# A change to a kernel

A Trainium2 kernel in Tile for eight cores. Each change is traced through the code before it is run; then its result is given, and at the end why.

## The inputs

From the reference program:

~~~python
kernel_name = 'mk_hybrid_d1_jaxref_r8_1381dd'
~~~

The reference program's inputs, by name, type and shape, before any split over the cores:

~~~text
L0_attn_a_x: bfloat16 [8, 512, 128]
L0_attn_a_attn_circuit_params: bfloat16 [16, 8]
L0_attn_a_ffn_circuit_params: bfloat16 [16]
L0_attn_a_w1: bfloat16 [512, 16]
L0_attn_a_b1: bfloat16 [512]
L0_attn_a_w2: bfloat16 [128, 512]
L0_attn_a_b2: bfloat16 [128]
L0_attn_a_gamma1: bfloat16 [128]
L0_attn_a_beta1: bfloat16 [128]
L0_attn_a_gamma2: bfloat16 [128]
L0_attn_a_beta2: bfloat16 [128]
L0_attn_b_wq: bfloat16 [128, 128]
L0_attn_b_wk: bfloat16 [128, 128]
L0_attn_b_wv: bfloat16 [128, 128]
L0_attn_b_wo: bfloat16 [128, 128]
L0_attn_b_rf: bfloat16 [32, 8]
L0_ffn_Wr: bfloat16 [8, 128]
L0_ffn_W1: bfloat16 [8, 128, 512]
L0_ffn_W2: bfloat16 [8, 512, 128]
~~~

## The kernel

This version passes the check below. Parts that the changes do not touch are left out, as marked.

~~~python
import math
import concourse.bass as bass
import concourse.tile as tile
from concourse import mybir
from concourse.kernels.custom_comms.mesh import tile_mesh_allgather_device
F32 = mybir.dt.float32
BF16 = mybir.dt.bfloat16
F16 = mybir.dt.float16
U32 = mybir.dt.uint32
ALU = mybir.AluOpType
ACT = mybir.ActivationFunctionType
AX = mybir.AxisListType
GROUPS = [list(range(8))]
MAGIC = 12582912.0
PI = math.pi
TWO_PI = 2.0 * math.pi
EPS = 1e-5
SIN_2PI = 6.283184
HALF_PI = 1.570796
def input_shard_spec():
    return {"L0_attn_a_x": (("core_a", "core_b", "hbm"), None, None)}
def kernel(tc, ins, outs):
# ... lines 23 to 31 left out
    ):
        def T(shape, dt, name):
            return cst.tile(shape, dt, name=name)
        def bank(tag, name, dt=F32):
            return ps.tile([128, 512 if dt == F32 else 1024], dt, tag=tag, name=name, bufs={"u": 3, "d": 3, "k": 2}[tag])
# ... lines 37 to 46 left out
        def bcast(name):
            t = T([128, 128], BF16, name)
            nc.sync.dma_start(out=t[:], in_=ins[pa + name][:].unsqueeze(0).to_broadcast([128, 128]))
            return t
# ... lines 51 to 73 left out
        nid = T([128, 128], F16, "nid")
        cneg = T([128, 128], BF16, "cneg")
# ... lines 76 to 81 left out
        q0 = [T([128, 2, 17], F32, f"q0{h}") for h in range(2)]
        q1 = [T([128, 2, 17], F32, f"q1{h}") for h in range(2)]
# ... lines 84 to 93 left out
        bm8b = T([128, 16], BF16, "bm8b")
# ... lines 95 to 99 left out
        def consts_route():
            g.iota(iota8[:], pattern=[[1, 8]], base=0, channel_multiplier=0, allow_small_or_imprecise_dtypes=True)
            g.affine_select(out=sut[:], in_=ones[:], compare_op=ALU.is_gt, fill=0.0, base=0, pattern=[[1, 128]], channel_multiplier=-1)
            g.affine_select(out=sui[:], in_=ones[:], compare_op=ALU.is_ge, fill=0.0, base=0, pattern=[[1, 128]], channel_multiplier=-1)
            yield
            g.iota(thr[:], pattern=[[1024, 9]], base=0, channel_multiplier=0, allow_small_or_imprecise_dtypes=True)
            g.memset(ones64[:], 1.0)
            yield
# ... lines 108 to 152 left out
        wT = T([128, 4, 128], BF16, "wT")
        Wp = [T([128, 512], BF16, f"Wp{i}") for i in range(2)]
# ... lines 155 to 191 left out
        def ln(xin, o, tag, mul=1.0):
            mv, rs = yield from ln_stats(xin, tag, mul)
            for t in range(2):
                v.tensor_scalar(out=o[:, t], in0=xin[:, t], scalar1=mv[:, t, 0:1], scalar2=rs[:, t:t + 1], op0=ALU.subtract, op1=ALU.mult)
        def frac(u, o, n, tag):
            t1 = T([128, 2, n], F32, "ca" + tag)
            v.tensor_scalar(out=t1[:], in0=u, scalar1=0.25, scalar2=MAGIC, op0=ALU.add, op1=ALU.add)
            v.scalar_tensor_tensor(out=o, in0=t1[:], scalar=MAGIC, in1=u, op0=ALU.subtract, op1=ALU.subtract)
        def transpose2(src, h, name):
            p = bank("d", "pt" + name, BF16)
            for t in range(2):
                pe.transpose(p[:, t * 128:(t + 1) * 128], src[:, t], ident[:])
            yield
            o = T([128, 256], BF16, "xT" + name)
            v.tensor_copy(o[:], p[:, 0:256])
            return o
        def stage_a(h):
            u = T([128, 2, 128], F32, f"u{h}")
            yield from ln(x[h], u, f"0{h}", TWO_PI * TWO_PI)
            aa = T([128, 2, 128], F32, f"aa{h}")
            frac(u[:], aa[:], 128, f"a{h}")
            aag = aa[:].rearrange("p t (h k) -> p (t h) k", k=8)
            s.activation(d0[h][:, :, 1:8], aag[:, :, 1:8], ACT.Sin, bias=halfpi[:], scale=-SIN_2PI)
            s.activation(d1[h][:, :, 0:1], aag[:, :, 0:1], ACT.Sin, bias=halfpi[:], scale=-SIN_2PI)
            yield
            ao = T([128, 2, 128], F32, f"ao{h}")
            v.tensor_tensor_scan(ao[:].rearrange("p a b -> p (a b)"), d0[h][:].rearrange("p a b -> p (a b)"),
                                 d1[h][:].rearrange("p a b -> p (a b)"), 0.0, op0=ALU.mult, op1=ALU.add)
            z = T([128, 2, 128], F32, f"z{h}")
            v.scalar_tensor_tensor(out=z[:], in0=u[:], scalar=TWO_PI, in1=ao[:], op0=ALU.mult, op1=ALU.add)
            mv, rs = yield from ln_stats(z, f"1{h}")
            uq = T([128, 2, 16], F32, f"uq{h}")
            for t in range(2):
                v.scalar_tensor_tensor(out=uq[:, t], in0=z[:, t, 0:16], scalar=mv[:, t, 0:1], in1=g1q[:], op0=ALU.subtract, op1=ALU.mult)
            for t in range(2):
                v.scalar_tensor_tensor(out=uq[:, t], in0=uq[:, t], scalar=rs[:, t:t + 1], in1=be1q[:], op0=ALU.mult, op1=ALU.add)
            qa = T([128, 2, 16], F32, f"qa{h}")
            frac(uq[:], qa[:], 16, f"q{h}")
            s.activation(q0[h][:, :, 1:16], qa[:, :, 1:16], ACT.Sin, bias=halfpi[:], scale=-SIN_2PI)
            s.activation(q1[h][:, :, 0:1], qa[:, :, 0:1], ACT.Sin, bias=halfpi[:], scale=-SIN_2PI)
            nmr = T([128, 2], F32, f"nmr{h}")
            v.scalar_tensor_tensor(out=nmr[:], in0=mv[:, :, 0], scalar=-1.0, in1=rs[:], op0=ALU.mult, op1=ALU.mult)
            yield
            qq = T([128, 2, 17], BF16, f"qq{h}")
            v.tensor_tensor_scan(qq[:].rearrange("p a b -> p (a b)"), q0[h][:].rearrange("p a b -> p (a b)"),
                                 q1[h][:].rearrange("p a b -> p (a b)"), 0.0, op0=ALU.mult, op1=ALU.add)
            pq = bank("d", f"pq{h}", BF16)
            for t in range(2):
                pe.transpose(pq[0:17, t * 128:(t + 1) * 128], qq[:, t], ident[:])
# ... lines 241 to 243 left out
            for t in range(2):
                s.activation(x1n[:, t], z[:, t], ACT.Identity, bias=nmr[:, t:t + 1], scale=rs[:, t:t + 1])
            x1 = T([128, 2, 128], F32, f"x1{h}")
            g.tensor_tensor(out=x1[:], in0=x1n[:], in1=g1[:].unsqueeze(1).to_broadcast([128, 2, 128]), op=ALU.mult)
            yield
            ph = [bank("u", f"ph{h}{k}") for k in range(2)]
            for j in range(4):
                pe.matmul(ph[j // 2][:, j % 2 * 256:j % 2 * 256 + 256], w1T[:, j], qT[:], start=True, stop=True)
            g.tensor_tensor(out=x1[:], in0=x1[:], in1=be1b[:].unsqueeze(1).to_broadcast([128, 2, 128]), op=ALU.add)
            hT = T([128, 4, 256], BF16, f"hT{h}")
            for k in range(2):
                s.activation(hT[:, 2 * k:2 * k + 2].rearrange("p a b -> p (a b)"), ph[k][:], ACT.Relu)
            yield
            pf = bank("d", f"pf{h}")
            for j in range(4):
                for t in range(2):
                    pe.matmul(pf[:, t * 128:(t + 1) * 128], hT[:, j, t * 128:(t + 1) * 128], w2T[:, j], start=j + t == 0, stop=j == 3, skip_group_check=True)
            y2 = T([128, 2, 128], F32, f"y2{h}")
            v.tensor_add(y2[:], x1[:], pf[:, 0:256].rearrange("p (a b) -> p a b", a=2))
            xa = T([128, 2, 128], F32, f"xa{h}")
            mv, rs = yield from ln_stats(y2, f"2{h}")
            for t in range(2):
                v.scalar_tensor_tensor(out=xa[:, t], in0=y2[:, t], scalar=mv[:, t, 0:1], in1=g2[:], op0=ALU.subtract, op1=ALU.mult)
            for t in range(2):
                v.scalar_tensor_tensor(out=xa[:, t], in0=xa[:, t], scalar=rs[:, t:t + 1], in1=bx[h][:, t], op0=ALU.mult, op1=ALU.add)
            return xa
        class Moe:
            pass
        def moe_begin(tag):
            m = Moe()
            m.tag = tag
            m.xT = [None, None]
            m.mx = T([128, 4, 8], F32, "mx" + tag)
            m.mi = T([128, 4, 8], U32, "mi" + tag)
            m.oh = T([128, 4, 2, 8], F32, "oh" + tag)
            m.cnt = T([128, 4, 8], BF16, "cnt" + tag)
            m.wc = None
            m.hs = {}
            m.units = [(h, e) for h in range(2) for e in range(8)]
            m.nup = m.ndown = 0
            m.pend = []
            return m
        def moe_front(m, h, xin):
            tag = f"{m.tag}{h}"
            xm = T([128, 2, 128], BF16, "xm" + tag)
            yield from ln(xin, xm, "m" + tag)
            yield
            m.xT[h] = yield from transpose2(xm, h, "m" + tag)
            pl = bank("d", "pl" + tag)
            for t in range(2):
                pe.matmul(pl[:, t * 8:(t + 1) * 8], m.xT[h][:, t * 128:(t + 1) * 128], wrT[:], start=True, stop=True)
            yield
            sl = slice(2 * h, 2 * h + 2)
            lg = T([128, 2, 8], F32, "lg" + tag)
            v.tensor_copy(lg[:].rearrange("p a b -> p (a b)"), pl[:, 0:16])
            for t in range(2):
                v.max(m.mx[:, 2 * h + t], lg[:, t])
            for t in range(2):
                v.max_index(m.mi[:, 2 * h + t], m.mx[:, 2 * h + t], lg[:, t])
            v.tensor_tensor(out=m.oh[:, sl], in0=iota8[:].unsqueeze(1).unsqueeze(1).to_broadcast([128, 2, 2, 8]),
                            in1=m.mi[:, sl, 0:2].unsqueeze(3).to_broadcast([128, 2, 2, 8]), op=ALU.is_equal)
            v.tensor_tensor(out=m.cnt[:, sl], in0=m.oh[:, sl, 0], in1=m.oh[:, sl, 1], op=ALU.add)
            yield
        def moe_route(m):
            tag = m.tag
            pc = bank("d", "pc" + tag)
            for t in range(4):
                pe.matmul(pc[:, 0:8], ones[:], m.cnt[:, t], start=t == 0, stop=t == 3)
            mine = T([128, 8], F32, "mine" + tag)
            v.tensor_copy(mine[:], pc[:, 0:8])
            every = T([128, 8, 8], F32, "every" + tag)
            tile_mesh_allgather_device(tc, every[:], mine[:], "R p f -> S p R f", replica_groups=GROUPS)
            yield
            pp = bank("d", "pp" + tag)
            ppv = pp[:, 0:32].rearrange("p (a b) -> p a b", a=4)
            mm = [(3, 0, 4, sut)]
            for t1 in range(3):
                mm.append((t1, 0, t1 + 1, sut))
                mm.append((t1, t1 + 1, 4, sui))
            for i, (t1, lo, hi, mat) in enumerate(mm):
                pe.matmul(ppv[:, lo:hi], mat[:], m.cnt[:, t1:t1 + 1].to_broadcast([128, hi - lo, 8]), start=i == 0, stop=i == len(mm) - 1, skip_group_check=True)
            dl = T([128, 4], F32, "dl" + tag)
            v.tensor_sub(dl[:], m.mx[:, :, 0], m.mx[:, :, 1])
            th = T([128, 4], F32, "th" + tag)
            s.activation(th[:], dl[:], ACT.Tanh, scale=0.5)
            w = T([128, 4, 2], F32, "w" + tag)
            g.tensor_scalar(out=w[:, :, 0], in0=th[:], scalar1=0.5, scalar2=0.5, op0=ALU.mult, op1=ALU.add)
            g.tensor_scalar(out=w[:, :, 1], in0=th[:], scalar1=-0.5, scalar2=0.5, op0=ALU.mult, op1=ALU.add)
            yield
            cx = T([128, 72], F32, "cx" + tag)
            ev = T([128, 8, 8], F32, "ev" + tag)
            v.memset(cx[:, 0:1], 0.0)
            v.tensor_copy(ev[:], every[:].rearrange("p r e -> p e r"))
            v.tensor_tensor_scan(cx[:, 1:65], ones64[:], ev[:].rearrange("p e r -> p (e r)"), 0.0, op0=ALU.mult, op1=ALU.add)
            base = cx[:].rearrange("p (e r) -> p e r", r=8)[:, 0:8, bass.ds(pid, 1)].rearrange("p e r -> p r e")
            pos = T([128, 4, 8], F32, "pos" + tag)
            v.tensor_tensor(out=pos[:], in0=ppv, in1=base.to_broadcast([128, 4, 8]), op=ALU.add)
            pm = T([128, 4, 2, 8], F32, "pm" + tag)
            v.tensor_tensor(out=pm[:], in0=m.oh[:], in1=pos[:].unsqueeze(2).to_broadcast([128, 4, 2, 8]), op=ALU.mult)
            pk = T([128, 4, 2], F32, "pk" + tag)
            v.tensor_reduce(pk[:], pm[:], axis=AX.X, op=ALU.add)
            ge = T([128, 8, 9], F32, "ge" + tag)
            v.tensor_tensor(out=ge[:], in0=pk[:].rearrange("p a b -> p (a b)").unsqueeze(2).to_broadcast([128, 8, 9]),
                            in1=thr[:].unsqueeze(1).to_broadcast([128, 8, 9]), op=ALU.is_ge)
            dd = T([128, 8, 8], F32, "dd" + tag)
            v.tensor_sub(dd[:], ge[:, :, 0:8], ge[:, :, 1:9])
            v.tensor_mul(dd[:], dd[:], w[:].rearrange("p a b -> p (a b)").unsqueeze(2).to_broadcast([128, 8, 8]))
            wc = T([128, 4, 8], F32, "wc" + tag)
            ddv = dd[:].rearrange("p (a k) e -> p a k e", k=2)
            v.tensor_add(wc[:], ddv[:, :, 0], ddv[:, :, 1])
            m.wc = wc
            yield
        def up(m):
            i = m.nup
            m.nup += 1
            h, e = m.units[i]
            w1v = W1[:, e].rearrange("d (p j) -> d p j", j=4)
            ht = hbp.tile([128, 4, 256], BF16, tag="h", name=f"h{e}{h}" + m.tag)
            for k in range(2):
                ph = bank("u", f"pe{e}{h}{k}" + m.tag)
                for j in range(2):
                    pe.matmul(ph[:, j * 256:(j + 1) * 256], w1v[:, :, 2 * k + j], m.xT[h][:], start=True, stop=True)
                s.activation(ht[:, 2 * k:2 * k + 2].rearrange("p a b -> p (a b)"), ph[:], ACT.Gelu)
            m.hs[i] = ht
        def down(m, tag="d", ts=(0, 1)):
# ... lines 369 to 371 left out
            if ts[0] == 0:
                po = bank(tag, f"po{e}{h}" + m.tag)
            else:
                po = bank(tag, f"po{e}{h}x" + m.tag)
            for t in ts:
                for j in range(4):
                    pe.matmul(po[:, t * 128:(t + 1) * 128], ht[:, j, t * 128:(t + 1) * 128], W2[:, e, j], start=j == 0, stop=j == 3)
            m.pend.append((i, po, ts))
            m.ndown += 1
        def combine(m, xa, res=None):
            i, po, ts = m.pend.pop(0)
            h, e = m.units[i]
            for t in ts:
                o = xa[h][:, t]
                if res is not None and e == 7:
                    o = res[h][:, t]
                v.scalar_tensor_tensor(out=o, in0=po[:, t * 128:(t + 1) * 128], scalar=m.wc[:, 2 * h + t, e:e + 1], in1=xa[h][:, t], op0=ALU.mult, op1=ALU.add)
        vv = [None, None]
        kf = [None, None]
        qf = [None, None]
        sc = [None, None]
        xTb = [None, None]
        def round_sub(pu, k, t1):
            v.tensor_scalar(out=t1[:, k * 512:(k + 1) * 512], in0=pu[k][:], scalar1=MAGIC, scalar2=MAGIC, op0=ALU.add, op1=ALU.subtract)
        def features(pu, o, tag):
            t1 = T([128, 1024], F16, "f1" + tag)
            for k in range(2):
                round_sub(pu, k, t1)
            yield
            for k in range(2):
                pe.matmul(pu[k][:], nid[:], t1[:, k * 512:(k + 1) * 512], start=False, stop=True, skip_group_check=True)
            yield
            sh = T([128, 1024], BF16, "sh" + tag)
            for k in range(2):
                c = slice(k * 512, (k + 1) * 512)
                s.activation(sh[:, c], pu[k][:], ACT.Sin, scale=PI)
                s.activation(o[:, 1, c], pu[k][:], ACT.Sin, scale=SIN_2PI)
                v.tensor_mul(o[:, 0, c], sh[:, c], sh[:, c])
            yield
        def b_norms(h, xa):
            tag = f"b{h}"
            xb = T([128, 2, 128], BF16, "xb" + tag)
            yield from ln(xa, xb, tag)
            yield
            xT = yield from transpose2(xb, h, tag)
            xTb[h] = xT
            yield
        def b_scales(h):
            tag = f"b{h}"
            xT = xTb[h]
            pqk = bank("d", "pqk" + tag)
            for i in range(2):
                pe.matmul(pqk[:, i * 256:(i + 1) * 256], wT[:, i], xT[:], start=True, stop=True)
            yield
            sq = T([128, 2, 256], F16, "sq" + tag)
            s.activation(sq[:].rearrange("p a b -> p (a b)"), pqk[:], ACT.Square)
            yield
            pn = bank("d", "pnn" + tag)
            for t in range(2):
                for i in range(2):
                    o = (t * 2 + i) * 16
                    pe.matmul(pn[:, o:o + 16], sq[:, i, t * 128:(t + 1) * 128], bm8b[:], start=True, stop=True)
                pe.matmul(pn[:, 128 + t * 128:256 + t * 128], xT[:, t * 128:(t + 1) * 128], wT[:, 2], start=True, stop=True)
            yield
            th = T([128, 64], F32, "bth" + tag)
            s.activation(th[:], pn[:, 0:64], ACT.Tanh, scale=1.0 / 32.0)
            a = T([128, 64], F32, "bea" + tag)
            b = T([128, 64], F32, "beb" + tag)
            e = g if h else v
            e.tensor_scalar(out=b[:], in0=th[:], scalar1=1.0, scalar2=None, op0=ALU.add)
            e.tensor_scalar(out=a[:], in0=th[:], scalar1=-1.0, scalar2=1.0, op0=ALU.mult, op1=ALU.add)
            v.reciprocal(b[:], b[:])
            t = T([128, 2, 2, 16], F32, "sc" + tag)
            tf = t[:].rearrange("p t i h -> p (t i h)")
            e.tensor_tensor(out=a[:], in0=a[:], in1=b[:], op=ALU.mult)
            if h:
                yield
                for k in range(3):
                    g.tensor_tensor(out=tf if k == 2 else a[:], in0=a[:], in1=a[:], op=ALU.mult)
            else:
                yield
                for k in range(3):
                    s.activation(tf if k == 2 else a[:], a[:], ACT.Square)
            iq = T([128, 2, 16], F32, "iq" + tag)
            g.tensor_scalar(out=iq[:], in0=t[:, :, 0], scalar1=1e6, scalar2=1e-30, op0=ALU.mult, op1=ALU.max)
            v.reciprocal(iq[:], iq[:])
            iqs[h] = iq
            vv[h] = T([128, 2, 16, 8], F32, "vv" + tag)
            v.tensor_copy(vv[h][:].rearrange("p t h d -> p (t h d)"), pn[:, 128:384])
            sc[h] = t
            yield
        def b_keys(h):
            xT = xTb[h]
            pu = [bank("u" if h else "k", f"puk{h}{t}") for t in range(2)]
            for t in range(2):
                pe.matmul(pu[t][:], xT[:, t * 128:(t + 1) * 128], Wp[1][:], start=True, stop=True, skip_group_check=True)
            yield
            kf[h] = T([128, 2, 1024], BF16, f"kf{h}")
            yield from features(pu, kf[h], f"k{h}")
        def b_queries(h):
            xT = xTb[h]
            pu = [bank("u", f"puq{h}{k}") for k in range(2)]
            for gg in range(4):
                pe.matmul(pu[gg // 2][:, gg % 2 * 256:gg % 2 * 256 + 256], Wp[0][:, gg * 128:(gg + 1) * 128], xT[:], start=gg % 2 == 0, stop=True, skip_group_check=True)
            yield
            qf[h] = T([128, 2, 1024], BF16, f"qf{h}")
            yield from features(pu, qf[h], f"q{h}")
        vp = [None, None]
        iqs = [None, None]
        def b_vp(h):
            t = T([128, 2, 16, 9], BF16, f"vp{h}")
            v.tensor_tensor(out=t[:, :, :, 0:8], in0=vv[h][:], in1=sc[h][:, :, 1].unsqueeze(3).to_broadcast([128, 2, 16, 8]), op=ALU.mult)
            v.tensor_copy(t[:, :, :, 8], sc[h][:, :, 1])
            vp[h] = t
        kv = T([128, 2, 4, 4, 9], BF16, "kv")
        pkv = [None]
        def b_kv_half(h):
            if h == 0:
                pkv[0] = bank("k", "pkv")
            p = pkv[0]
            for t in range(2):
                for c in range(2):
                    for gg in range(4):
                        o = (c * 4 + gg) * 36
                        rhs = vp[h][:, t, gg * 4:(gg + 1) * 4].rearrange("p a b -> p (a b)")
                        pe.matmul(p[:, o:o + 36], kf[h][:, c, t * 512 + gg * 128:t * 512 + (gg + 1) * 128], rhs,
                                  start=h + t + c + gg == 0, stop=h + t == 2, skip_group_check=True)
                pe.matmul(p[:, 0:144], cneg[:], vp[h][:, t].rearrange("p a b -> p (a b)"), start=False, stop=False, skip_group_check=True)
        def b_kv():
            for c in range(2):
                v.tensor_tensor(out=kv[:, c], in0=pkv[0][:, c * 144:(c + 1) * 144].rearrange("p (a h e) -> p a h e", a=4, h=4),
                                in1=kvm[:, c].unsqueeze(1).unsqueeze(3).to_broadcast([128, 4, 4, 9]), op=ALU.mult)
        def b_out(h, xa):
            pn = bank("d", f"pnum{h}")
            for t in range(2):
                pe.matmul(pn[:, t * 144:(t + 1) * 144], cneg[:], kv[:, 0].rearrange("p g a b -> p (g a b)"), start=t == 0, stop=False, skip_group_check=True)
                for gg in range(4):
                    o = pn[:, t * 144 + gg * 36:t * 144 + (gg + 1) * 36]
                    sl = slice(gg * 256 + t * 128, gg * 256 + (t + 1) * 128)
                    kc = kv[:, 0, gg].rearrange("p a b -> p (a b)")
                    ks = kv[:, 1, gg].rearrange("p a b -> p (a b)")
                    pe.matmul(o, qf[h][:, 0, sl], kc, start=False, stop=False, skip_group_check=True)
                    pe.matmul(o, qf[h][:, 1, sl], ks, start=False, stop=True, skip_group_check=True)
            yield
            pv = pn[:, 0:288].rearrange("p (t h e) -> p t h e", t=2, h=16)
            z = T([128, 2, 16], F32, f"zz{h}")
            v.tensor_tensor(out=z[:], in0=pv[:, :, :, 8], in1=iqs[h][:], op=ALU.max)
            v.reciprocal(z[:], z[:])
            att = T([128, 2, 16, 8], BF16, f"att{h}")
            v.tensor_tensor(out=att[:], in0=pv[:, :, :, 0:8], in1=z[:].unsqueeze(3).to_broadcast([128, 2, 16, 8]), op=ALU.mult)
            yield
            aT = yield from transpose2(att[:].rearrange("p t h d -> p t (h d)"), h, f"o{h}")
            po = bank("d", f"po_att{h}")
            for t in range(2):
                pe.matmul(po[:, t * 128:(t + 1) * 128], aT[:, t * 128:(t + 1) * 128], wT[:, 3], start=True, stop=True)
            yield
            v.tensor_add(xa[:], xa[:], po[:, 0:256].rearrange("p (a b) -> p a b", a=2))
        def step(gen, n=1):
            for _ in range(n):
                if next(gen, "end") == "end":
                    return False
            return True
        def drain(gen):
            while step(gen):
                pass
        def alternate(*gens):
            gens = list(gens)
            while gens:
                gens = [q for q in gens if step(q)]
        xa = [None, None]
        m1 = moe_begin("a")
        m2 = moe_begin("b")
        res = [T([128, 2, 128], BF16, f"res{h}") for h in range(2)]
        ov = out.rearrange("r (p t) d -> p r t d", p=128)
        def finish(h, ts):
            n = len(ts)
            allr = T([128, 8, n * 128], BF16, f"allr{h}{ts[0]}")
            tile_mesh_allgather_device(tc, allr[:], res[h][:, ts[0]:ts[0] + n].rearrange("p a b -> p (a b)"), "R p f -> S p R f",
                                       replica_groups=GROUPS, stream=f"out{h}{ts[0]}")
            nc.sync.dma_start(out=ov[:, :, 2 * h + ts[0]:2 * h + ts[0] + n], in_=allr[:].rearrange("p r (t d) -> p r t d", t=n))
        def chain_a(h):
            xa[h] = yield from stage_a(h)
            yield
            yield from moe_front(m1, h, xa[h])
        def chain_b(h):
            yield from b_out(h, xa[h])
            yield
            yield from moe_front(m2, h, xa[h])
        def lead(gen, n=1):
            with tc.high_priority(offset=LEAD):
                return step(gen, n)
        nwarm = [0]
        def warm(n, cols=512):
            nwarm[0] += 1
            p = bank("u", f"warm{nwarm[0]}")
            for _ in range(n):
                pe.matmul(p[:, 0:cols], ident[:], ones[:].unsqueeze(1).to_broadcast([128, cols // 128, 128]), start=True, stop=True)
        def moe_start(m, c0, c1, ahead):
            while m.xT[0] is None:
                lead(c0)
            up(m)
            lead(c0)
            for _ in range(ahead):
                up(m)
            while m.xT[1] is None:
                step(c1)
            while lead(c0):
                pass
            up(m)
            drain(c1)
            r = moe_route(m)
            with tc.high_priority(offset=LEAD):
                step(r)
                up(m)
                step(r)
            up(m)
            down(m, "k")
            up(m)
            down(m, "k")
            up(m)
            down(m)
            while m.nup < 9:
                up(m)
            lead(r, 99)
        def moe_pair(m, res=None):
            if m.nup < 16:
                up(m)
            if m.pend:
                combine(m, xa, res)
            while m.ndown < m.nup and (m.nup - m.ndown > LAG or m.nup == 16):
                down(m)
                combine(m, xa, res)
                if m.nup == 16:
                    break
            if m.ndown >= 8:
                while m.pend:
                    combine(m, xa, res)
        LEAD = 80
        LAG = 5
        with tc.manual_schedule(engines={pe.engine, s.engine}):
            c0, c1, pr = chain_a(0), chain_a(1), prep_a()
            lead(c0)
            step(pr)
            for i in range(4):
                lead(c0)
                step(c1)
                step(pr, 3)
                if i == 2:
                    drain(pr)
                    pb_gen = prep_b()
                    step(pb_gen, 5)
            lead(c0)
            step(c1)
            lead(c0)
            step(c1)
            drain(pb_gen)
            warm(4)
            lead(c0)
            step(c1)
            warm(5)
            lead(c0)
            step(c1)
            while m1.xT[0] is None:
                lead(c0)
                warm(1)
            moe_start(m1, c0, c1, 3)
            while m1.ndown < 8:
                moe_pair(m1)
            n0 = b_norms(0, xa[0])
            step(n0)
            moe_pair(m1)
            step(n0)
            moe_pair(m1)
            moe_pair(m1)
            step(n0)
            moe_pair(m1)
            drain(n0)
            while m1.ndown < 16:
                moe_pair(m1)
            n1 = b_norms(1, xa[1])
            lead(n1)
            k0, c0, q0 = b_keys(0), b_scales(0), b_queries(0)
            s.preload_act_table_set("silu_and_others")
            step(k0)
            step(k0)
            step(c0)
            step(k0)
            step(c0)
            step(q0)
            step(k0)
            step(q0)
            step(c0)
            step(q0)
            step(c0)
            drain(q0)
            lead(n1)
            warm(5)
            lead(n1)
            warm(1)
            lead(n1)
            k1, c1, q1 = b_keys(1), b_scales(1), b_queries(1)
            lead(n1)
            lead(c1)
            lead(k1)
            lead(k1)
            lead(c1)
            lead(c1)
            drain(c0)
            b_vp(0)
            b_kv_half(0)
            lead(k1)
            lead(c1)
            lead(k1)
            step(q1)
            step(q1)
            lead(c1, 9)
            with tc.high_priority(offset=LEAD):
                b_vp(1)
            lead(k1)
            step(q1)
            warm(2)
            b_kv_half(1)
            with tc.high_priority(offset=LEAD):
                b_kv()
            drain(q1)
            c0, c1 = chain_b(0), chain_b(1)
            lead(c0)
            lead(c0)
            step(c1)
            warm(1)
            lead(c0)
            warm(1)
            lead(c0)
            step(c1)
            step(c1)
            warm(1)
            step(c1)
            warm(8)
            lead(c0)
            step(c1)
            lead(c0)
            warm(1)
            moe_start(m2, c0, c1, 2)
            while m2.ndown < 8:
                moe_pair(m2, res)
            while m2.pend:
                combine(m2, xa, res)
            finish(0, (0, 1))
            while m2.nup < 16:
                moe_pair(m2, res)
            first = m2.ndown
            for t in range(2):
                m2.ndown = first
                while m2.ndown < 16:
                    down(m2, ts=(t,))
                    combine(m2, xa, res)
                finish(1, (t,))
~~~

## The check

Each version is built for the chip and then run in the instruction-level simulator with its race detector on. The run must end, and the outputs must be finite and agree with the reference within bounds. A version can fail by a data race, a semaphore race, a deadlock, NaN or inf, wrong values, a read of memory that it has not written, or a refusal by the build. The simulator fills memory that was never written with NaN and refuses most reads of bytes that still belong to an earlier tile. Tile gives a tile its slot at its first write; tiles of one tag take their slots in the order in which the code first writes them, while other ready work may be reordered; a deadlock over slots is found when the kernel is built.

## Change 1, to the kernel above

~~~diff
--- before.py
+++ after.py
@@ -386,122 +386,102 @@
                 if res is not None and e == 7:
                     o = res[h][:, t]
                 v.scalar_tensor_tensor(out=o, in0=po[:, t * 128:(t + 1) * 128], scalar=m.wc[:, 2 * h + t, e:e + 1], in1=xa[h][:, t], op0=ALU.mult, op1=ALU.add)
-        vv = [None, None]
-        kf = [None, None]
-        qf = [None, None]
-        sc = [None, None]
         xTb = [None, None]
-        def round_sub(pu, k, t1):
-            v.tensor_scalar(out=t1[:, k * 512:(k + 1) * 512], in0=pu[k][:], scalar1=MAGIC, scalar2=MAGIC, op0=ALU.add, op1=ALU.subtract)
-        def features(pu, o, tag):
-            t1 = T([128, 1024], F16, "f1" + tag)
-            for k in range(2):
-                round_sub(pu, k, t1)
-            yield
-            for k in range(2):
-                pe.matmul(pu[k][:], nid[:], t1[:, k * 512:(k + 1) * 512], start=False, stop=True, skip_group_check=True)
-            yield
-            sh = T([128, 1024], BF16, "sh" + tag)
-            for k in range(2):
-                c = slice(k * 512, (k + 1) * 512)
-                s.activation(sh[:, c], pu[k][:], ACT.Sin, scale=PI)
-                s.activation(o[:, 1, c], pu[k][:], ACT.Sin, scale=SIN_2PI)
-                v.tensor_mul(o[:, 0, c], sh[:, c], sh[:, c])
-            yield
         def b_norms(h, xa):
             tag = f"b{h}"
             xb = T([128, 2, 128], BF16, "xb" + tag)
             yield from ln(xa, xb, tag)
             yield
-            xT = yield from transpose2(xb, h, tag)
-            xTb[h] = xT
-            yield
-        def b_scales(h):
-            tag = f"b{h}"
-            xT = xTb[h]
-            pqk = bank("d", "pqk" + tag)
-            for i in range(2):
-                pe.matmul(pqk[:, i * 256:(i + 1) * 256], wT[:, i], xT[:], start=True, stop=True)
-            yield
-            sq = T([128, 2, 256], F16, "sq" + tag)
-            s.activation(sq[:].rearrange("p a b -> p (a b)"), pqk[:], ACT.Square)
-            yield
-            pn = bank("d", "pnn" + tag)
-            for t in range(2):
+            xTb[h] = yield from transpose2(xb, h, tag)
+        class Feat:
+            def __init__(self, h, keys):
+                self.h, self.keys = h, keys
+                self.tag = f"{'k' if keys else 'q'}{h}"
+                self.o = T([128, 2, 1024], BF16, "fo" + self.tag)
+                self.t1 = T([128, 1024], F16, "f1" + self.tag)
+                self.sh = T([128, 1024], BF16, "sh" + self.tag)
+            def mm(self, k):
+                xT = xTb[self.h]
+                if k == 0:
+                    self.pu = [bank("k" if self.keys and self.h == 0 else "u", f"pu{self.tag}{j}") for j in range(2)]
+                if self.keys:
+                    pe.matmul(self.pu[k][:], xT[:, k * 128:(k + 1) * 128], Wp[1][:], start=True, stop=True, skip_group_check=True)
+                else:
+                    for j in range(2):
+                        gg = 2 * k + j
+                        pe.matmul(self.pu[k][:, j * 256:(j + 1) * 256], Wp[0][:, gg * 128:(gg + 1) * 128], xT[:], start=j == 0, stop=True, skip_group_check=True)
+            def rnd(self, k):
+                v.tensor_scalar(out=self.t1[:, k * 512:(k + 1) * 512], in0=self.pu[k][:], scalar1=MAGIC, scalar2=MAGIC, op0=ALU.add, op1=ALU.subtract)
+            def sub(self, k):
+                pe.matmul(self.pu[k][:], nid[:], self.t1[:, k * 512:(k + 1) * 512], start=False, stop=True, skip_group_check=True)
+            def sins(self):
+                for k in range(2):
+                    s.activation(self.sh[:, k * 512:(k + 1) * 512], self.pu[k][:], ACT.Sin, scale=PI)
+                for k in range(2):
+                    s.activation(self.o[:, 1, k * 512:(k + 1) * 512], self.pu[k][:], ACT.Sin, scale=SIN_2PI)
+            def sq(self, k, e):
+                c = slice(k * 512, (k + 1) * 512)
+                e.tensor_tensor(out=self.o[:, 0, c], in0=self.sh[:, c], in1=self.sh[:, c], op=ALU.mult)
+        class Scale:
+            def __init__(self, h):
+                self.h = h
+                self.tag = f"b{h}"
+                self.vp = T([128, 2, 16, 9], BF16, f"vp{h}")
+                self.t = T([128, 2, 2, 16], F32, f"sc{h}")
+                self.iq = T([128, 2, 16], F32, f"iq{h}")
+            def mm_qk(self):
+                self.pqk = bank("d", "pqk" + self.tag)
                 for i in range(2):
-                    o = (t * 2 + i) * 16
-                    pe.matmul(pn[:, o:o + 16], sq[:, i, t * 128:(t + 1) * 128], bm8b[:], start=True, stop=True)
-                pe.matmul(pn[:, 128 + t * 128:256 + t * 128], xT[:, t * 128:(t + 1) * 128], wT[:, 2], start=True, stop=True)
-            yield
-            th = T([128, 64], F32, "bth" + tag)
-            s.activation(th[:], pn[:, 0:64], ACT.Tanh, scale=1.0 / 32.0)
-            a = T([128, 64], F32, "bea" + tag)
-            b = T([128, 64], F32, "beb" + tag)
-            e = g if h else v
-            e.tensor_scalar(out=b[:], in0=th[:], scalar1=1.0, scalar2=None, op0=ALU.add)
-            e.tensor_scalar(out=a[:], in0=th[:], scalar1=-1.0, scalar2=1.0, op0=ALU.mult, op1=ALU.add)
-            v.reciprocal(b[:], b[:])
-            t = T([128, 2, 2, 16], F32, "sc" + tag)
-            tf = t[:].rearrange("p t i h -> p (t i h)")
-            e.tensor_tensor(out=a[:], in0=a[:], in1=b[:], op=ALU.mult)
-            if h:
-                yield
+                    pe.matmul(self.pqk[:, i * 256:(i + 1) * 256], wT[:, i], xTb[self.h][:], start=True, stop=True)
+            def square(self):
+                self.sq = T([128, 2, 256], F16, "sq" + self.tag)
+                s.activation(self.sq[:].rearrange("p a b -> p (a b)"), self.pqk[:], ACT.Square)
+            def mm_n(self):
+                self.pn = pn = bank("d", "pnn" + self.tag)
+                for t in range(2):
+                    for i in range(2):
+                        o = (t * 2 + i) * 16
+                        pe.matmul(pn[:, o:o + 16], self.sq[:, i, t * 128:(t + 1) * 128], bm8b[:], start=True, stop=True)
+                    pe.matmul(pn[:, 128 + t * 128:256 + t * 128], xTb[self.h][:, t * 128:(t + 1) * 128], wT[:, 2], start=True, stop=True)
+            def tanh(self):
+                self.th = T([128, 64], F32, "bth" + self.tag)
+                s.activation(self.th[:], self.pn[:, 0:64], ACT.Tanh, scale=1.0 / 32.0)
+            def ratio(self):
+                self.a = T([128, 64], F32, "bea" + self.tag)
+                b = T([128, 64], F32, "beb" + self.tag)
+                v.tensor_scalar(out=b[:], in0=self.th[:], scalar1=1.0, scalar2=None, op0=ALU.add)
+                v.tensor_scalar(out=self.a[:], in0=self.th[:], scalar1=-1.0, scalar2=1.0, op0=ALU.mult, op1=ALU.add)
+                v.reciprocal(b[:], b[:])
+                v.tensor_tensor(out=self.a[:], in0=self.a[:], in1=b[:], op=ALU.mult)
+            def power(self):
                 for k in range(3):
-                    g.tensor_tensor(out=tf if k == 2 else a[:], in0=a[:], in1=a[:], op=ALU.mult)
-            else:
-                yield
-                for k in range(3):
-                    s.activation(tf if k == 2 else a[:], a[:], ACT.Square)
-            iq = T([128, 2, 16], F32, "iq" + tag)
-            g.tensor_scalar(out=iq[:], in0=t[:, :, 0], scalar1=1e6, scalar2=1e-30, op0=ALU.mult, op1=ALU.max)
-            v.reciprocal(iq[:], iq[:])
-            iqs[h] = iq
-            vv[h] = T([128, 2, 16, 8], F32, "vv" + tag)
-            v.tensor_copy(vv[h][:].rearrange("p t h d -> p (t h d)"), pn[:, 128:384])
-            sc[h] = t
-            yield
-        def b_keys(h):
-            xT = xTb[h]
-            pu = [bank("u" if h else "k", f"puk{h}{t}") for t in range(2)]
-            for t in range(2):
-                pe.matmul(pu[t][:], xT[:, t * 128:(t + 1) * 128], Wp[1][:], start=True, stop=True, skip_group_check=True)
-            yield
-            kf[h] = T([128, 2, 1024], BF16, f"kf{h}")
-            yield from features(pu, kf[h], f"k{h}")
-        def b_queries(h):
-            xT = xTb[h]
-            pu = [bank("u", f"puq{h}{k}") for k in range(2)]
-            for gg in range(4):
-                pe.matmul(pu[gg // 2][:, gg % 2 * 256:gg % 2 * 256 + 256], Wp[0][:, gg * 128:(gg + 1) * 128], xT[:], start=gg % 2 == 0, stop=True, skip_group_check=True)
-            yield
-            qf[h] = T([128, 2, 1024], BF16, f"qf{h}")
-            yield from features(pu, qf[h], f"q{h}")
-        vp = [None, None]
-        iqs = [None, None]
-        def b_vp(h):
-            t = T([128, 2, 16, 9], BF16, f"vp{h}")
-            v.tensor_tensor(out=t[:, :, :, 0:8], in0=vv[h][:], in1=sc[h][:, :, 1].unsqueeze(3).to_broadcast([128, 2, 16, 8]), op=ALU.mult)
-            v.tensor_copy(t[:, :, :, 8], sc[h][:, :, 1])
-            vp[h] = t
+                    s.activation(self.t[:].rearrange("p t i h -> p (t i h)") if k == 2 else self.a[:], self.a[:], ACT.Square)
+            def values(self):
+                g.tensor_copy(self.vp[:, :, :, 8], self.t[:, :, 1])
+                v.tensor_tensor(out=self.vp[:, :, :, 0:8], in0=self.pn[:, 128:384].rearrange("p (t h d) -> p t h d", t=2, h=16),
+                                in1=self.t[:, :, 1].unsqueeze(3).to_broadcast([128, 2, 16, 8]), op=ALU.mult)
+            def floor(self):
+                g.tensor_scalar(out=self.iq[:], in0=self.t[:, :, 0], scalar1=1e6, scalar2=1e-30, op0=ALU.mult, op1=ALU.max)
+                v.reciprocal(self.iq[:], self.iq[:])
         kv = T([128, 2, 4, 4, 9], BF16, "kv")
         pkv = [None]
-        def b_kv_half(h):
+        def b_kv_half(h, K, S):
             if h == 0:
                 pkv[0] = bank("k", "pkv")
             p = pkv[0]
             for t in range(2):
-                for c in range(2):
+                pe.matmul(p[:, 0:144], cneg[:], S.vp[:, t].rearrange("p a b -> p (a b)"), start=h + t == 0, stop=False, skip_group_check=True)
+                for c in (1, 0):
                     for gg in range(4):
                         o = (c * 4 + gg) * 36
-                        rhs = vp[h][:, t, gg * 4:(gg + 1) * 4].rearrange("p a b -> p (a b)")
-                        pe.matmul(p[:, o:o + 36], kf[h][:, c, t * 512 + gg * 128:t * 512 + (gg + 1) * 128], rhs,
-                                  start=h + t + c + gg == 0, stop=h + t == 2, skip_group_check=True)
-                pe.matmul(p[:, 0:144], cneg[:], vp[h][:, t].rearrange("p a b -> p (a b)"), start=False, stop=False, skip_group_check=True)
+                        rhs = S.vp[:, t, gg * 4:(gg + 1) * 4].rearrange("p a b -> p (a b)")
+                        pe.matmul(p[:, o:o + 36], K.o[:, c, t * 512 + gg * 128:t * 512 + (gg + 1) * 128], rhs,
+                                  start=False, stop=h + t == 2, skip_group_check=True)
         def b_kv():
             for c in range(2):
                 v.tensor_tensor(out=kv[:, c], in0=pkv[0][:, c * 144:(c + 1) * 144].rearrange("p (a h e) -> p a h e", a=4, h=4),
                                 in1=kvm[:, c].unsqueeze(1).unsqueeze(3).to_broadcast([128, 4, 4, 9]), op=ALU.mult)
-        def b_out(h, xa):
+        def b_out(h, xa, Q, S):
             pn = bank("d", f"pnum{h}")
             for t in range(2):
                 pe.matmul(pn[:, t * 144:(t + 1) * 144], cneg[:], kv[:, 0].rearrange("p g a b -> p (g a b)"), start=t == 0, stop=False, skip_group_check=True)
@@ -510,12 +490,12 @@
                     sl = slice(gg * 256 + t * 128, gg * 256 + (t + 1) * 128)
                     kc = kv[:, 0, gg].rearrange("p a b -> p (a b)")
                     ks = kv[:, 1, gg].rearrange("p a b -> p (a b)")
-                    pe.matmul(o, qf[h][:, 0, sl], kc, start=False, stop=False, skip_group_check=True)
-                    pe.matmul(o, qf[h][:, 1, sl], ks, start=False, stop=True, skip_group_check=True)
+                    pe.matmul(o, Q.o[:, 0, sl], kc, start=False, stop=False, skip_group_check=True)
+                    pe.matmul(o, Q.o[:, 1, sl], ks, start=False, stop=True, skip_group_check=True)
             yield
             pv = pn[:, 0:288].rearrange("p (t h e) -> p t h e", t=2, h=16)
             z = T([128, 2, 16], F32, f"zz{h}")
-            v.tensor_tensor(out=z[:], in0=pv[:, :, :, 8], in1=iqs[h][:], op=ALU.max)
+            v.tensor_tensor(out=z[:], in0=pv[:, :, :, 8], in1=S.iq[:], op=ALU.max)
             v.reciprocal(z[:], z[:])
             att = T([128, 2, 16, 8], BF16, f"att{h}")
             v.tensor_tensor(out=att[:], in0=pv[:, :, :, 0:8], in1=z[:].unsqueeze(3).to_broadcast([128, 2, 16, 8]), op=ALU.mult)
@@ -538,6 +518,7 @@
             gens = list(gens)
             while gens:
                 gens = [q for q in gens if step(q)]
+        K, Q, S = [], [], []
         xa = [None, None]
         m1 = moe_begin("a")
         m2 = moe_begin("b")
@@ -554,7 +535,7 @@
             yield
             yield from moe_front(m1, h, xa[h])
         def chain_b(h):
-            yield from b_out(h, xa[h])
+            yield from b_out(h, xa[h], Q[h], S[h])
             yield
             yield from moe_front(m2, h, xa[h])
         def lead(gen, n=1):
@@ -567,17 +548,18 @@
             for _ in range(n):
                 pe.matmul(p[:, 0:cols], ident[:], ones[:].unsqueeze(1).to_broadcast([128, cols // 128, 128]), start=True, stop=True)
         def moe_start(m, c0, c1, ahead):
-            while m.xT[0] is None:
+            if m.xT[0] is None:
+                while m.xT[0] is None:
+                    lead(c0)
+                up(m)
                 lead(c0)
-            up(m)
-            lead(c0)
-            for _ in range(ahead):
+                for _ in range(ahead):
+                    up(m)
+                while m.xT[1] is None:
+                    step(c1)
                 up(m)
-            while m.xT[1] is None:
-                step(c1)
             while lead(c0):
                 pass
-            up(m)
             drain(c1)
             r = moe_route(m)
             with tc.high_priority(offset=LEAD):
@@ -648,70 +630,103 @@
             drain(n0)
             while m1.ndown < 16:
                 moe_pair(m1)
-            n1 = b_norms(1, xa[1])
-            lead(n1)
-            k0, c0, q0 = b_keys(0), b_scales(0), b_queries(0)
-            s.preload_act_table_set("silu_and_others")
-            step(k0)
-            step(k0)
-            step(c0)
-            step(k0)
-            step(c0)
-            step(q0)
-            step(k0)
-            step(q0)
-            step(c0)
-            step(q0)
-            step(c0)
-            drain(q0)
-            lead(n1)
-            warm(5)
-            lead(n1)
-            warm(1)
-            lead(n1)
-            k1, c1, q1 = b_keys(1), b_scales(1), b_queries(1)
-            lead(n1)
-            lead(c1)
-            lead(k1)
-            lead(k1)
-            lead(c1)
-            lead(c1)
-            drain(c0)
-            b_vp(0)
-            b_kv_half(0)
-            lead(k1)
-            lead(c1)
-            lead(k1)
-            step(q1)
-            step(q1)
-            lead(c1, 9)
-            with tc.high_priority(offset=LEAD):
-                b_vp(1)
-            lead(k1)
-            step(q1)
-            warm(2)
-            b_kv_half(1)
-            with tc.high_priority(offset=LEAD):
+            with tc.manual_schedule(engines={v.engine, g.engine}):
+                n1 = b_norms(1, xa[1])
+                step(n1)
+                s.preload_act_table_set("silu_and_others")
+                for h in range(2):
+                    K.append(Feat(h, True))
+                    Q.append(Feat(h, False))
+                    S.append(Scale(h))
+                K0, K1, Q0, Q1, S0, S1 = *K, *Q, *S
+                K0.mm(0)
+                K0.mm(1)
+                Q0.mm(0)
+                Q0.mm(1)
+                K0.rnd(0)
+                K0.sub(0)
+                S0.mm_qk()
+                S0.square()
+                K0.rnd(1)
+                K0.sub(1)
+                S0.mm_n()
+                K0.sins()
+                step(n1)
+                Q0.rnd(0)
+                Q0.sub(0)
+                warm(2)
+                step(n1)
+                step(n1)
+                K0.sq(0, g)
+                K0.sq(1, g)
+                Q0.rnd(1)
+                K1.mm(0)
+                K1.mm(1)
+                Q0.sub(1)
+                S0.tanh()
+                S1.mm_qk()
+                S1.square()
+                Q0.sins()
+                K1.rnd(0)
+                K1.sub(0)
+                K1.rnd(1)
+                S1.mm_n()
+                K1.sub(1)
+                S0.ratio()
+                S0.power()
+                S1.tanh()
+                K1.sins()
+                S1.ratio()
+                S1.power()
+                S0.values()
+                Q1.mm(0)
+                Q1.mm(1)
+                b_kv_half(0, K0, S0)
+                Q1.rnd(0)
+                Q1.sub(0)
+                K1.sq(0, v)
+                Q1.rnd(1)
+                Q1.sub(1)
+                K1.sq(1, v)
+                S1.values()
+                Q0.sq(0, g)
+                Q0.sq(1, g)
+                Q1.sins()
+                S0.floor()
+                S1.floor()
+                warm(2)
+                b_kv_half(1, K1, S1)
                 b_kv()
-            drain(q1)
-            c0, c1 = chain_b(0), chain_b(1)
-            lead(c0)
-            lead(c0)
-            step(c1)
-            warm(1)
-            lead(c0)
-            warm(1)
-            lead(c0)
-            step(c1)
-            step(c1)
-            warm(1)
-            step(c1)
-            warm(8)
-            lead(c0)
-            step(c1)
-            lead(c0)
-            warm(1)
-            moe_start(m2, c0, c1, 2)
+                Q1.sq(0, v)
+                Q1.sq(1, v)
+                c0, c1 = chain_b(0), chain_b(1)
+                step(c0)
+                step(c1)
+                step(c0)
+                step(c0)
+                step(c1)
+                step(c1)
+                step(c0)
+                step(c1)
+                step(c0)
+                step(c0)
+                warm(2)
+                step(c1)
+                step(c1)
+                warm(6)
+                step(c0)
+                step(c0)
+                warm(2)
+                step(c0)
+                up(m2)
+                step(c1)
+                step(c1)
+                up(m2)
+                step(c0)
+                step(c1)
+                up(m2)
+                step(c1)
+                moe_start(m2, c0, c1, 0)
             while m2.ndown < 8:
                 moe_pair(m2, res)
             while m2.pend:
~~~

### Trace

1. Hunks in the diff's order.
- `vv`, `kf`, `qf`, `sc`, `iqs`, `round_sub`, `features`, `b_scales`, `b_keys`, `b_queries` and `b_vp` go. Classes `Feat` (tiles `fo`, `f1`, `sh`; PSUM tags "k" for keys of half 0, "u" otherwise) and `Scale` (PSUM tag "d"; `vp`, `sc`, `iq`) replace them.
- `b_norms` loses its trailing yield.
- `b_kv_half` takes `K, S`; the `cneg` matmul moves first and carries the only start; `c` runs (1, 0).
- `b_out` takes `Q`, `S`, and `chain_b` passes `Q[h]`, `S[h]` to it. Lists `K, Q, S` appear.
- `moe_start` puts the early `up` calls under `if m.xT[0] is None`.
- The attention part of the main schedule is rewritten inside `tc.manual_schedule(engines={v.engine, g.engine})`, nested in the block for `pe.engine, s.engine`.

2. New names: who writes before the first read? `K.append`, `Q.append` and `S.append` run before the unpacking `*K, *Q, *S`, which gives K0, K1, Q0, Q1, S0, S1 in that order. `self.pu` is set in `mm(0)`, which every object calls before `mm(1)`, `rnd`, `sub` and `sins`. `S.vp` column 8 is written by `g.tensor_copy` and columns 0:8 by `v.tensor_tensor` in `values`, both ahead of the `b_kv_half` that uses it. `S.iq` is written by `floor` before `chain_b` reads it. Each name has its writer.

3. Is `xTb[1]` set when `K1.mm(0)` reads it? `n1` is stepped four times before it. With j yields in `ln_stats`, `b_norms` needs j yields, one after `ln`, one in `transpose2`, and then the end: j+3 calls. Four calls suffice for j of at most 1. `ln_stats` is left out, so j cannot be read. The first `up(m2)` comes after nine `step(c0)`: `b_out` has four yields, `chain_b` one, then j, one and one in `moe_front`, so call j+8 sets `xT[0]`. Nine again fits j = 1. The two places agree; nothing can be charged here.

4. PSUM accumulation in `b_kv_half`. At h=0, t=0 the `cneg` matmul on `p[:, 0:144]` has start=True. The Trainium skill's PSUM page states that such a matmul clears the bits over the whole 2 KiB bank in the quadrants written. So columns 144:288 (c=1) have clear bits and their first matmul overwrites, while columns 0:144 accumulate. Later matmuls all add, and columns reach 7*36+36 = 288 of 512. The sum is the same as before in another order. No stale data enters.

5. Operand legality. `sq` on `g` uses SBUF tiles `sh` and `o`. `values` lets `g` read `self.t` (SBUF), while the PSUM read of `pn` is on `v`. `v.tensor_tensor` there has one PSUM input. `power`, `tanh` and `square` on `s` are legal. `floor` on `g` reads SBUF only. No GpSimd operand is in PSUM.

6. `moe_start` for m1. The caller loops `while m1.xT[0] is None` beforehand, so the `if` is now false and the early `up` calls are skipped. `while lead(c0)` and `drain(c1)` still run, so both `xT` exist. Then up, up, down, up, down, up, down and the loop to nup = 9; each `down` has nup above ndown. Slower, but the values stand. For m2 three `up` calls come before it, all on h=0 units.

7. Tag "u" slots, by first write. `bank` gives "u" three slots. `Q0` (not keys) takes "u" in `mm(0)` and `mm(1)`: call them Q0a and Q0b in slots 0 and 1, the Gelu readers of m1's banks having come earlier. `K0` is in the two "k" banks. `warm(2)` takes slot 2 and has no reader, so slot 2 is free once its matmuls end. `K1` has keys and h=1, so `"k" if self.keys and self.h == 0 else "u"` gives "u". `K1.mm(0)` takes slot 2. `K1.mm(1)` is a first write of a fourth "u" tile while Q0a, Q0b and K1a are live. Which of them can be released first?

8. Follow each release.
- K1a is last accessed by `K1.sins`, far later than `K1.mm(1)` in the code.
- Q0a is last accessed by the second loop of `Q0.sins`, the `SIN_2PI` activation with k=0.
- Q0b is last accessed by the `SIN_2PI` activation with k=1.
The activation order in `sins` is sh k=0, sh k=1, o k=0, o k=1. Hence even Q0a's last read stands behind the sh k=1 read of Q0b on ScalarE. That read needs the result of `Q0.sub(1)`, a PE matmul into Q0b.

9. Where is `Q0.sub(1)` on PE? The code reads `K1.mm(0)`, `K1.mm(1)`, `Q0.sub(1)`. The outer block `manual_schedule(engines={pe.engine, s.engine})` is still open, so PE and ScalarE keep code order, and the inner block adds `v` and `g`. `K1.mm(1)` waits for a "u" slot; the slot waits for `Q0.sins`; `Q0.sins` waits for `Q0.sub(1)`; `Q0.sub(1)` is queued behind `K1.mm(1)` on PE. That is a cycle.

10. A second path closes it too. On ScalarE, `S1.square()` precedes `Q0.sins()`, and it needs `S1.mm_qk()`, also a PE matmul after `K1.mm(1)`. So `Q0.sins` cannot start even without the sub dependency. Without `warm(2)`, Q0a, Q0b, K1a and K1b are still four tiles for three slots, so the cycle does not rest on the warm bank.

11. Did the earlier order avoid this? There, the `step(q0)` calls and `drain(q0)` emitted all of Q0's sub and sin work before any K1 bank was written, and K1's four `lead(k1)` steps up to the sines preceded the first write of q1. So the removed order carried the slot safety. One doubt remains: if the inner block replaced the engine set rather than adding to it, PE could run `Q0.sub(1)` ahead of the blocked `K1.mm(1)`. The printed nesting and the hand-placed PE order point to adding.

12. Later places, briefly. `Q1.mm` follows `K1.sins`, so its banks come free. Tag "d" holds pnn0, pqk1 and pnn1 at most around `S1.mm_n`, which is three, and pqk1 ends at `S1.square`. `pkv` needs one "k" bank, released by `K0.sins` earlier. None adds a fault.

13. Weighing. The only fault found is the "u" slot cycle at `K1.mm(1)` against `Q0.sub(1)`. With PE and ScalarE in code order it is independent of timing, and it would be met while slots are allotted at build. The forecast is a deadlock, with the nested-block semantics as the remaining uncertainty.

Verdict before the run: it deadlocks (chance of passing: 14 in 100).

### Result

The version deadlocked.

~~~text
concourse.bass_interp.DeadlockException: Deadlock detected!
Tile puk11_984 (needed by I-986, InstMatmult from kernel.py::408) is waiting for a slot of tag 'u' of pool 'ps' (bufs=3); all of that tag's slots are held by puk10_983, puq00_942, puq01_943.
If the tiles on a line above must be live at the same time, raise bufs= for their tag or give some of them another tag.
Core 0, ins I-987, InstMatmult from kernel.py::416 deadlocked waiting for instruction I-986, InstMatmult from kernel.py::408 to start in instruction I-987
Core 0, ins I-991, InstMatmult from kernel.py::435 deadlocked waiting for instruction I-987, InstMatmult from kernel.py::416 to start in instruction I-991
Core 0, ins I-992, InstMatmult from kernel.py::435 deadlocked waiting for instruction I-991, InstMatmult from kernel.py::435 to start in instruction I-992
Core 0, ins I-994, InstActivation from kernel.py::438 deadlocked waiting for instruction I-991, InstMatmult from kernel.py::435 to complete in instruction I-994
Core 0, ins I-994, InstActivation from kernel.py::438 deadlocked waiting for instruction I-992, InstMatmult from kernel.py::435 to complete in instruction I-994
Core 0, ins I-995, InstActivation from kernel.py::419 deadlocked waiting for instruction I-994, InstActivation from kernel.py::438 to start in instruction I-995
Core 0, ins I-996, InstActivation from kernel.py::419 deadlocked waiting for instruction I-987, InstMatmult from kernel.py::416 to complete in instruction I-996
Core 0, ins I-996, InstActivation from kernel.py::419 deadlocked waiting for instruction I-995, InstActivation from kernel.py::419 to start in instruction I-996
Core 0, ins I-997, InstActivation from kernel.py::421 deadlocked waiting for instruction I-996, InstActivation from kernel.py::419 to start in instruction I-997
Core 0, ins I-997, InstActivation from kernel.py::421 deadlocked waiting for instruction I-995, InstActivation from /op
~~~

## Trying a fix

Steps 7 to 10 found this. The message's puk11_984 is the bank of `K1.mm(1)` (I-986); puk10_983, puq00_942 and puq01_943 hold the three "u" slots; `Q0.sub(1)` is I-987, and `Q0.sins()` starts at I-995. `K1.mm(1)` has to follow `Q0.sins()`.

~~~diff
--- before.py
+++ after.py
@@ -662,5 +662,4 @@
                 Q0.rnd(1)
                 K1.mm(0)
-                K1.mm(1)
                 Q0.sub(1)
                 S0.tanh()
@@ -668,4 +667,5 @@
                 S1.square()
                 Q0.sins()
+                K1.mm(1)
                 K1.rnd(0)
                 K1.sub(0)
~~~

`Q0.sub(1)` and `S1.mm_qk()` now precede the wait for a slot, so `Q0.sins()` can finish and release Q0's banks. `K1.rnd(1)` and `K1.sub(1)` still follow their matmul. `Q1.mm(1)` needs a K1 bank, whose last reader `K1.sins()` comes earlier in code and waits for nothing behind it. Tag "d" stays within three. The risk left is a fault hidden behind this one, in the tail where VectorE and GpSimd keep code order around the allgather. Chance of passing: 77 in 100.

The patched version passed the check.

The pass confirms that moving `K1.mm(1)` behind `Q0.sins()` cures the fault, for a program that was simulated and not run on a chip. It also removes the risk that the forecast left in the tail. K1's first matmul keeps its early place. Moving both K1 matmuls behind `Q0.sins()` would also serve. The two hunks are one move.

## Why change 1 failed

The rule is that a tile's first write waits for a slot of its tag, and that the slot's release must not depend on anything queued behind that write on an engine held to code order. The slot count comes from `bufs={"u": 3, "d": 3, "k": 2}[tag]`, and the in-order wait from the message. In the earlier kernel K1 also used "u", but the `step(q0)` calls and `drain(q0)` placed Q0's sub and sines before K1's first write.

On a chip. The build stops while the instructions are being ordered, so no program exists and nothing reaches a chip.

The trace in hindsight. The forecast was right. Steps 7 to 9 decided it. Step 10's second path also appears in the message, through the `mm_qk` matmuls and the Square. Step 11's doubt, whether the inner `manual_schedule` replaces the outer engine set, is settled: PE and ScalarE instructions are shown waiting for their predecessors to start. Step 3 rested on the left-out `ln_stats`; the patched version, which keeps those step counts, passed. Its pass also agrees with step 12's clearing of the remaining banks.

To carry over. When a reordering interleaves users of one tag on engines held to code order, count the tag's live tiles at each first write. Where they fill the slots, check that the last access of some holder depends on nothing queued behind that write.
